# A change to a kernel

A Trainium2 kernel in Tile. Each change is traced through the code before it is run; then its result is given, and at the end why.

## The inputs

The reference program's inputs, by name, type and shape:

~~~text
x: float32 [4, 512, 256]
ctx_1024: float32 [4, 1024, 256]
mask_1x1xSxS2_ik0: int32 [1, 1, 512, 1024]
L0_attn_w_qkv: float32 [256, 3072]
L0_attn_w_o: float32 [1024, 256]
L0_attn_log_p: float32 [16, 1, 1]
L0_attn_log_a: float32 [16, 1, 1]
L0_attn_w1: float32 [32, 32]
L0_attn_b1: float32 [32]
L0_attn_w2: float32 [32, 16]
L0_attn_b2: float32 [16]
L0_xattn_Wq: float32 [256, 256]
L0_xattn_Wk: float32 [256, 256]
L0_xattn_Wv: float32 [256, 256]
L0_xattn_Wo: float32 [256, 256]
L0_xattn_bo: float32 [256]
L0_ffn_Wq: float32 [256, 512]
L0_ffn_Wk: float32 [256, 512]
L0_ffn_Ws: float32 [256, 40]
L0_ffn_Wd: float32 [256, 40]
L0_ffn_Wv: float32 [5, 256, 64]
L0_ffn_Wo: float32 [5, 64, 256]
L1_attn_W_qkv: float32 [768, 256]
L1_attn_W_o: float32 [256, 256]
L1_xattn_w_q: float32 [256, 256]
L1_xattn_b_q: float32 [256]
L1_xattn_w_k: float32 [256, 256]
L1_xattn_b_k: float32 [256]
L1_xattn_w_v: float32 [256, 256]
L1_xattn_b_v: float32 [256]
L1_xattn_w_o: float32 [256, 256]
L1_xattn_b_o: float32 [256]
L1_ffn_gate_w: float32 [32, 256]
L1_ffn_gate_bias: float32 [32]
L1_ffn_w_gate: float32 [32, 128, 256]
L1_ffn_w_up: float32 [32, 128, 256]
L1_ffn_w_down: float32 [32, 256, 128]
L1_ffn_sh_gate: float32 [256, 256]
L1_ffn_sh_up: float32 [256, 256]
L1_ffn_sh_down: float32 [256, 256]
~~~

## The kernel

This version passes the check below. Parts that the changes do not touch are left out, as marked.

~~~python
from contextlib import ExitStack
import numpy as np
import concourse.bass as bass
import concourse.tile as tile
from concourse import mybir
from concourse.masks import make_identity
F32 = mybir.dt.float32
BF16 = mybir.dt.bfloat16
I32 = mybir.dt.int32
AF = mybir.ActivationFunctionType
ALU = mybir.AluOpType
AX = mybir.AxisListType
PSUM = bass.MemoryType.PSUM
P = 128
B, S, D = 4, 512, 256
NT = B * S // P
TB = S // P
SC = 1024
H = 16
FH, FE, FD = 8, 5, 64
E, NX = 32, 34
EPS = 1e-5
BIG = -float(2 ** 30)
NEG = -1e30
class Ctx:
    pass
def t_(pool, shape, dtype, tag, bufs=None):
    return pool.tile(list(shape), dtype, name=tag, tag=tag, bufs=bufs)
def layernorm_T(k, work, b, xnT):
    nc = k.nc
    mv = t_(work, [P, TB, 2], F32, "ln_mv", 2)
    for i in range(TB):
        st = t_(work, [P, 6], F32, "ln_st", 2)
        nc.vector.bn_stats(out=st, in_=k.x[:, b * TB + i, :])
        nc.vector.bn_aggr(out=mv[:, i, :], in_=st)
    rstd = t_(work, [P, TB], F32, "ln_rstd", 2)
    nc.vector.tensor_scalar(rstd, mv[:, :, 1], EPS, None, ALU.add)
    nc.gpsimd.tensor_tensor(rstd, rstd, k.mhalf[:, 0:TB], ALU.pow)
    for i in range(TB):
        xn = t_(work, [P, D], F32, "ln_xn", 2)
        nc.vector.tensor_scalar(
            xn, k.x[:, b * TB + i, :], mv[:, i, 0:1], rstd[:, i : i + 1], ALU.subtract, ALU.mult
        )
        tp = k.ps()
        for c in range(2):
            nc.tensor.transpose(tp[:, c * P : (c + 1) * P], xn[:, c * P : (c + 1) * P], k.ident)
        nc.scalar.copy(
            xnT[:, :, i * P : (i + 1) * P], tp[:, 0:256].rearrange("p (c t) -> p c t", c=2)
        )
def proj(k, out, lhsT, rhs, start=True, stop=True):
    for c in range(2):
        k.nc.tensor.matmul(
            out, lhsT=lhsT(c), rhs=rhs(c), start=start and c == 0, stop=stop and c == 1
        )
def add_to_x(k, tok, y):
    k.nc.vector.tensor_tensor(k.x[:, tok, :], k.x[:, tok, :], y, ALU.add)
def l0_attn(k, a):
    nc = k.nc
    with ExitStack() as ctx:
        wp = ctx.enter_context(k.tc.tile_pool(name="a0_w", bufs=1))
        work = ctx.enter_context(k.tc.tile_pool(name="a0_work", bufs=1))
        k.big = ctx.enter_context(k.tc.tile_pool(name="a0_big", bufs=2, space=PSUM))
        k.small = ctx.enter_context(k.tc.tile_pool(name="a0_small", bufs=4, space=PSUM))
        k.ps = lambda: t_(k.small, [P, 512], F32, "small")
        wqk = t_(wp, [P, 2, 2, 8, P], F32, "wqk")
# ... lines 66 to 80 left out
        wo = t_(wp, [P, 8, D], F32, "wo")
# ... lines 82 to 87 left out
        nc.scalar.activation(sq, sq, AF.Ln, bias=k.one[:, 0:1])
# ... lines 89 to 91 left out
        nc.scalar.activation(ker, ker, AF.Ln, bias=k.one[:, 0:1], scale=sp[:, 1:2])
# ... lines 93 to 130 left out
def l0_attn_block(k, work, b, ib, qk, v, w):
    nc = k.nc
    w1s, w1k, w2, b1, ker, kerm, wo = w
# ... lines 134 to 170 left out
    nmax = t_(work, [P, 16], F32, "nmax", 2)
# ... lines 172 to 197 left out
    den = t_(work, [P, 16], F32, "den", 2)
# ... lines 199 to 241 left out
    add_to_x(k, b * TB + ib, y[:, :D])
def heads16(k, work, prep, nk, y_rows, causal=False, mask_q=None, mask_kT=None):
    nc = k.nc
    nh, nkb = nk // 512, nk // P
    n, ng = nkb, 4 * B
    ahead = n + 2
    batch, mx, pts, avs, uns, tps, oTs = {}, {}, {}, {}, {}, {}, {}
    def scores(g, s):
        b, c = divmod(g, 4)
        qT, kT, _ = batch[b]
        qb, kh = divmod(s, nh)
        if s == 0:
            mx[g] = t_(work, [P, TB, nh, 4], F32, "mx", 3)
        w = (qb + 1) * P if causal else 512
        ps = [k.ps() for _ in range(4)]
        for h in range(4):
            nc.tensor.matmul(
                ps[h][:, :w],
                lhsT=qT[h * 32 : h * 32 + 32, c, qb * P : (qb + 1) * P],
                rhs=kT[h * 32 : h * 32 + 32, c, kh * 512 : kh * 512 + w],
                start=True, stop=not causal, tile_position=(h * 32, 0),
            )
        if causal:
            for h in range(4):
                nc.tensor.matmul(
                    ps[h][:, w - P : w], lhsT=k.identb, rhs=k.ahead, start=False, stop=True
                )
        for h in range(4):
            to = mx[g][:, qb, kh, h : h + 1]
            if mask_q is None:
                nc.vector.tensor_reduce(to, ps[h][:, :w], AX.X, ALU.max)
            else:
                junk = t_(work, [P, 512], BF16, "junk", 2)
                nc.vector.tensor_tensor_reduce(
                    out=junk, in0=ps[h], in1=mask_q[:, qb, kh * 512 : kh * 512 + 512],
                    scale=1.0, scalar=-3.0e38, op0=ALU.add, op1=ALU.max, accum_out=to,
                )
    def fold(g):
        b, c = divmod(g, 4)
        qT = batch[b][0]
# ... lines 282 to 289 left out
        tp = k.ps()
# ... lines 291 to 295 left out
    def attend(g, kb):
        b, c = divmod(g, 4)
        qT, kT, _ = batch[b]
# ... lines 299 to 301 left out
        ps = [k.ps() for _ in range(4)]
# ... lines 303 to 315 left out
        pT = t_(work, [P, 4, 512], F32, "pT", 3)
        for h in range(4):
            nc.scalar.activation(pT[:, h, :w], ps[h][:, :w], AF.Exp)
        pts[g, kb] = pT
    def output(g, kb):
        b, c = divmod(g, 4)
        v = batch[b][2]
        q0 = kb * P if causal else 0
        pT = pts.pop((g, kb))
        if kb == 0:
            avs[g] = t_(k.avp, [P, 512], F32, "av")
        for h in range(4):
            nc.tensor.matmul(
                avs[g][h * 32 : h * 32 + 32, q0:],
                lhsT=v[:, kb, (c * 4 + h) * 32 : (c * 4 + h) * 32 + 32],
                rhs=pT[:, h, : S - q0], start=kb == 0, stop=kb == nkb - 1,
                tile_position=(0, h * 32),
            )
        if kb == nkb - 1:
            uns[g] = t_(work, [P, 512], F32, "un", 2)
            nc.scalar.copy(uns[g], avs.pop(g))
    def divide(g):
        un = uns.pop(g)
        tp = k.ps()
        for qb in range(TB):
            nc.tensor.transpose(tp[:, qb * P : (qb + 1) * P], un[:, qb * P : (qb + 1) * P], k.ident)
        tp = tp.rearrange("p (x e) -> p x e", e=32)
        rec = t_(work, [P, 16, 1], F32, "rec", 2)
        nc.vector.reciprocal(rec, tp[:, :, 16:17])
        on = t_(work, [P, 16, 32], F32, "on", 2)
        nc.vector.tensor_tensor(on, tp, rec.to_broadcast([P, 16, 32]), ALU.mult)
        tps[g] = on
    def turn(g):
        b, c = divmod(g, 4)
        on = tps.pop(g)
        tp = k.ps()
        for qb in range(TB):
            nc.tensor.transpose(
                tp[:, qb * P : (qb + 1) * P],
                on[:, qb * 4 : qb * 4 + 4, :].rearrange("p h e -> p (h e)"), k.ident,
            )
        if c == 0:
            oTs[b] = t_(work, [P, 4, S], F32, "oT", 2)
        nc.scalar.copy(oTs[b][:, c, :], tp)
    def rows(b):
        oT = oTs.pop(b)
        for i in range(TB):
            y_rows(b, i, oT[:, :, i * P : (i + 1) * P])
    todo = {}
    def at(t, f, *x):
        todo.setdefault(t, []).append((f, x))
    def begin(b):
        qT, kT, v, units = prep(b)
        batch[b] = qT, kT, v
        return units
    with k.tc.manual_schedule(engines={mybir.EngineType.PE}):
        for u in begin(0):
            u()
        for g in range(ng):
            at(g * n - 1, fold, g)
            at((g + 1) * n + 1, divide, g)
            at((g + 1) * n + 2, turn, g)
            if g % 4 == 3:
                at((g + 1) * n + 3, rows, g // 4)
        for b in range(1, B):
            t0, t1 = (b - 1) * 4 * n + 1, b * 4 * n - ahead
            def spread(b=b, t0=t0, t1=t1):
                units = begin(b)
                for i, u in enumerate(units):
                    at(t0 + i * (t1 - t0) // len(units), u)
            at(t0 - 1, spread)
        for t in range(-ahead, ng * n + 4):
            if 0 <= t < ng * n:
                attend(*divmod(t, n))
            for f, x in todo.pop(t, ()):
                f(*x)
            if t + ahead < ng * n:
                scores(*divmod(t + ahead, n))
            if 1 <= t <= ng * n:
                output(*divmod(t - 1, n))
def pools16(k, ctx, name):
    wp = ctx.enter_context(k.tc.tile_pool(name=name + "_w", bufs=1))
    work = ctx.enter_context(k.tc.tile_pool(name=name + "_work", bufs=1))
    ring = ctx.enter_context(k.tc.tile_pool(name=name + "_ring", bufs=7, space=PSUM))
    k.avp = ctx.enter_context(k.tc.tile_pool(name=name + "_av", bufs=1, space=PSUM))
    k.ps = lambda: t_(ring, [P, 512], F32, "ps")
    return wp, work
def padded_v(k, wp, nb):
    out = []
    for i in range(2):
        v = t_(wp, [P, nb, 512], F32, f"v{i}")
        ve = v.rearrange("p b (h e) -> p (b h) e", e=32)
        k.nc.gpsimd.memset(ve[:, :, 17:32], 0.0)
        k.nc.gpsimd.memset(ve[:, :, 16:17], 1.0)
        out.append(v)
    return out
def heads_of(v, e):
    return v.rearrange("p a (h e) -> p a h e", e=e)
def pools(k, ctx, name):
    wp = ctx.enter_context(k.tc.tile_pool(name=name + "_w", bufs=1))
    work = ctx.enter_context(k.tc.tile_pool(name=name + "_work", bufs=1))
    k.big = ctx.enter_context(k.tc.tile_pool(name=name + "_big", bufs=3, space=PSUM))
    k.small = ctx.enter_context(k.tc.tile_pool(name=name + "_small", bufs=2, space=PSUM))
    k.ps = lambda: t_(k.small, [P, 512], F32, "small")
    return wp, work
def load(k, wp, a, name, dtype=F32, eng=None):
    w = t_(wp, a[name].shape, dtype, name)
    (eng or k.nc.sync).dma_start(out=w, in_=a[name])
    return w
def xattn(k, a, pre, masked):
    nc = k.nc
    with ExitStack() as ctx:
        wp, work = pools16(k, ctx, pre)
        wq, wk, wv, wo, bqk = (
            load(k, wp, a, pre + n) for n in ("wq", "wk", "wv", "wo", "bqk")
        )
        bv = load(k, wp, a, pre + "bv") if masked else None
        vs = padded_v(k, wp, SC // P)
        mask_q = mask_kT = None
        scale = t_(wp, [P, S], F32, "scale")
        if masked:
            mask_q, mask_kT = masks(k, wp, work, a, scale)
        else:
            nc.gpsimd.memset(scale, 0.25)
        def prep(b):
            cT = t_(work, [P, 2, SC], F32, "cT", 1)
            nc.sync.dma_start(out=cT, in_=a["ctxT"][:, b])
            xnT = t_(work, [P, 2, S], F32, "xnT", 2)
            kT = t_(work, [P, 4, SC], F32, "kT", 2)
            v = vs[b % 2]
            qT = t_(work, [P, 4, S], F32, "qT", 2)
            def keys(c, n):
                ps = k.ps()
                proj(
                    k, ps, lambda i: wk[:, i, c * P : (c + 1) * P],
                    lambda i: cT[:, i, n * 512 : (n + 1) * 512],
                )
                nc.scalar.activation(
                    kT[:, c, n * 512 : (n + 1) * 512], ps, AF.Identity, bias=bqk[:, 4 + c : 5 + c]
                )
            def values(kb):
                ps = k.ps()
                for j in range(2):
                    proj(
                        k, ps[:, j * D : (j + 1) * D],
                        lambda i: cT[:, i, (kb + j) * P : (kb + j + 1) * P], lambda i: wv[:, i, :],
                    )
                to = heads_of(v[:, kb : kb + 2, :], 32)[:, :, :, 0:16]
                of = heads_of(ps.rearrange("p (a c) -> p a c", a=2), 16)
                if masked:
                    for j in range(2):
                        nc.vector.tensor_tensor(
                            to[:, j], of[:, j], bv.rearrange("p (h e) -> p h e", e=16), ALU.add
                        )
                else:
                    nc.vector.tensor_copy(to, of)
            def queries(c):
                ps = k.ps()
                proj(k, ps, lambda i: wq[:, i, c * P : (c + 1) * P], lambda i: xnT[:, i, :])
                nc.vector.scalar_tensor_tensor(
                    qT[:, c, :], ps, bqk[:, c : c + 1], scale, ALU.add, ALU.mult
                )
            units = [lambda: layernorm_T(k, work, b, xnT)]
            units += [lambda c=c, n=n: keys(c, n) for c in range(4) for n in range(2)]
            units += [lambda kb=kb: values(kb) for kb in range(0, SC // P, 2)]
            units += [lambda c=c: queries(c) for c in range(4)]
            return qT, kT, v, units
        def y_rows(b, i, oT):
            y = k.ps()
            for c in range(4):
                nc.tensor.matmul(y[:, :D], lhsT=oT[:, c, :], rhs=wo[:, c, :], start=c == 0, stop=c == 3)
            add_to_x(k, b * TB + i, y[:, :D])
        heads16(k, work, prep, SC, y_rows, mask_q=mask_q, mask_kT=mask_kT)
def masks(k, wp, work, a, scale):
    nc = k.nc
# ... lines 491 to 495 left out
    for i in range(TB):
        mi = t_(work, [P, SC], I32, "mi", 1)
        nc.sync.dma_start(out=mi, in_=a["mask_q"][:, i, :])
        nc.vector.tensor_scalar(mask_q[:, i, :], mi, 0.0, None, ALU.is_equal)
    nc.vector.tensor_reduce(none, mask_q, AX.X, ALU.min)
    nc.vector.tensor_scalar(none, none, -BIG, BIG, ALU.mult, ALU.add)
    for i in range(TB):
        nc.vector.tensor_scalar(mask_q[:, i, :], mask_q[:, i, :], none[:, i : i + 1], None, ALU.mult)
    for i in range(0, SC // P, 2):
        mi = t_(work, [P, 2, S], I32, "mi", 1)
        nc.scalar.dma_start(out=mi, in_=a["mask_kT"][:, i : i + 2, :])
        nc.vector.tensor_scalar(mask_kT[:, i : i + 2, :], mi, 0.0, None, ALU.is_equal)
    ps = k.ps()
    for i in range(SC // P):
        nc.tensor.matmul(ps, lhsT=ones, rhs=mask_kT[:, i, :], start=i == 0, stop=i == SC // P - 1)
    nc.vector.tensor_scalar(scale, ps, SC - 0.5, 0.25, ALU.is_lt, ALU.mult)
    big = t_(work, [P, 1, S], F32, "un", 2)
    nc.vector.tensor_scalar(big[:, 0, :], scale, 4.0 * BIG, None, ALU.mult)
    nc.vector.tensor_tensor(mask_kT, mask_kT, big.to_broadcast([P, SC // P, S]), ALU.mult)
    return mask_q, mask_kT
def l0_xattn(k, a):
    xattn(k, a, "l0x_", False)
def l1_xattn(k, a):
    xattn(k, a, "l1x_", True)
def l1_attn(k, a):
    nc = k.nc
    with ExitStack() as ctx:
        wp, work = pools16(k, ctx, "l1a")
        wqk, wv, wo, tab, one16 = (
            load(k, wp, a, "l1a_" + n) for n in ("wqk", "wv", "wo", "tab", "one16")
        )
        vs = padded_v(k, wp, TB)
        def prep(b):
            xnT = t_(work, [P, 2, S], F32, "xnT", 2)
            qk = [t_(work, [P, 4, S], F32, n, 2) for n in ("qT", "kT")]
            v = vs[b % 2]
            def turned(side, c):
                t = t_(work, [P, 2, 512], F32, "rope", 2)
                for n in range(2):
                    ps = k.ps()
                    proj(
                        k, ps, lambda i: wqk[:, i, side, n, c * P : (c + 1) * P],
                        lambda i: xnT[:, i, :],
                    )
                    nc.vector.tensor_tensor(t[:, n], ps, tab[:, side, n], ALU.mult)
                if side == 0:
                    nc.gpsimd.tensor_tensor(qk[0][:, c, :], t[:, 0], t[:, 1], ALU.add)
                else:
                    nc.vector.scalar_tensor_tensor(
                        qk[1][:, c, :], t[:, 0], one16[:, 0:1], t[:, 1], ALU.add, ALU.add
                    )
            def values(i):
                ps = k.ps()
                for j in range(2):
                    proj(
                        k, ps[:, j * D : (j + 1) * D],
                        lambda c: xnT[:, c, (i + j) * P : (i + j + 1) * P], lambda c: wv[:, c, :],
                    )
                nc.scalar.copy(
                    heads_of(v[:, i : i + 2, :], 32)[:, :, :, 0:16],
                    heads_of(ps.rearrange("p (a c) -> p a c", a=2), 16),
                )
            units = [lambda: layernorm_T(k, work, b, xnT)]
            units += [lambda c=c, s=s: turned(s, c) for c in range(4) for s in range(2)]
            units += [lambda i=i: values(i) for i in range(0, TB, 2)]
            return qk[0], qk[1], v, units
        def y_rows(b, i, oT):
            y = k.ps()
            for c in range(4):
                nc.tensor.matmul(y[:, :D], lhsT=oT[:, c, :], rhs=wo[:, c, :], start=c == 0, stop=c == 3)
            add_to_x(k, b * TB + i, y[:, :D])
        heads16(k, work, prep, S, y_rows, causal=True)
def top2(k, work, g):
    nc = k.nc
    n = g.shape[1]
    shape = [P, n, FE, FE]
    this, other = g.unsqueeze(3).to_broadcast(shape), g.unsqueeze(2).to_broadcast(shape)
    beats = t_(work, shape, F32, "beats", 2)
    nc.vector.tensor_tensor(beats, other, this, ALU.is_gt)
    ties = t_(work, shape, F32, "ties", 2)
    nc.vector.tensor_tensor(ties, other, this, ALU.is_equal)
    before = k.before5.rearrange("p (a b) -> p a b", a=FE).unsqueeze(1).to_broadcast(shape)
    nc.gpsimd.tensor_tensor(ties, ties, before, ALU.mult)
    nc.gpsimd.tensor_tensor(beats, beats, ties, ALU.add)
    m = t_(work, [P, n, FE], F32, "top2", 2)
    nc.vector.tensor_reduce(m, beats, AX.X, ALU.add)
    nc.vector.tensor_scalar(m, m, 1.5, None, ALU.is_lt)
    return m
def l0_ffn(k, a):
    nc = k.nc
    with ExitStack() as ctx:
        wp, work = pools(k, ctx, "l0f")
        wqk, wg, wo = (load(k, wp, a, "l0f_" + n) for n in ("wqk", "wg", "wo"))
        k.before5 = load(k, wp, a, "before5")
        for b in range(B):
            xnT = t_(work, [P, 2, S], F32, "xnT", 2)
            layernorm_T(k, work, b, xnT)
            qT = t_(work, [P, 4, S], F32, "qT", 2)
            kT = t_(work, [P, 4, S], F32, "kT", 2)
            for c in range(4):
                ps = t_(k.big, [P, 2, 512], F32, "big")
                for side in range(2):
                    proj(
                        k, ps[:, side, :], lambda i: wqk[:, i, side, c * P : (c + 1) * P],
                        lambda i: xnT[:, i, :],
                    )
                nc.scalar.mul(qT[:, c, :], ps[:, 0, :], 0.125)
                nc.vector.tensor_copy(kT[:, c, :], ps[:, 1, :])
            v = t_(work, [P, TB, FH * FD], F32, "v", 2)
            sel = []
            for i in range(TB):
                ps = t_(k.small, [P, 512], F32, "small")
                proj(
                    k, ps[:, :400], lambda c: xnT[:, c, i * P : (i + 1) * P], lambda c: wg[:, c, :]
                )
                gx = t_(work, [P, 400], F32, "gx", 2)
                nc.scalar.copy(gx, ps[:, :400])
                m = t_(work, [P, 16, FE], F32, "sel", 6)
                nc.gpsimd.tensor_copy(m, top2(k, work, gx[:, :80].rearrange("p (h e) -> p h e", e=FE)))
                sel.append(m)
                sg = t_(work, [P, FH, FE], F32, "sg", 2)
                nc.scalar.activation(
                    sg, gx[:, :40].rearrange("p (h e) -> p h e", e=FE), AF.Sigmoid
                )
                nc.gpsimd.tensor_tensor(sg, sg, m[:, :FH], ALU.mult)
                shape = [P, FH, FD, FE]
                t = t_(work, shape, F32, "mix", 2)
                xv = gx[:, 80:].rearrange("p (e d) -> p d e", e=FE)
                for h in range(FH):
                    nc.gpsimd.tensor_tensor(
                        t[:, h], xv, sg[:, h : h + 1, :].to_broadcast([P, FD, FE]), ALU.mult
                    )
                nc.vector.tensor_reduce(
                    v[:, i, :].rearrange("p (h d) -> p h d", h=FH), t, AX.X, ALU.add
                )
            for i in range(TB):
                l0_ffn_rows(k, work, b, i, qT, kT, v, sel[i], wo)
def l0_ffn_rows(k, work, b, i, qT, kT, v, m, wo):
    nc = k.nc
    nmax = t_(work, [P, FH], F32, "nmax", 2)
    den = t_(work, [P, FH], F32, "den", 2)
    pT = t_(work, [P, FH, TB, P], F32, "pT", 2)
    for c in range(4):
        ps = t_(k.big, [P, 2, 512], F32, "big")
        for r in range(2):
            rows = slice(r * 64, r * 64 + 64)
            nc.tensor.matmul(
                ps[:, r, :], lhsT=qT[rows, c, i * P : (i + 1) * P], rhs=kT[rows, c, :],
                start=True, stop=True,
            )
        nc.vector.tensor_reduce(nmax[:, c * 2 : c * 2 + 2], ps, AX.X, ALU.max, negate=True)
        for r in range(2):
            h = c * 2 + r
            pr = t_(work, [P, 512], F32, "pr", 3)
            nc.scalar.activation(
                pr, ps[:, r, :], AF.Exp, bias=nmax[:, h : h + 1], accum_out=den[:, h : h + 1]
            )
            tp = t_(k.small, [P, 512], F32, "small")
            for j in range(TB):
                nc.tensor.transpose(tp[:, j * P : (j + 1) * P], pr[:, j * P : (j + 1) * P], k.ident)
            to = pT[:, h].rearrange("p j q -> p (j q)")
            if r:
                nc.scalar.copy(to, tp)
            else:
                nc.vector.tensor_copy(to, tp)
    av = t_(k.small, [P, 512], F32, "small")
    for h in range(FH):
        for j in range(TB):
            nc.tensor.matmul(
                av[:, h * FD : (h + 1) * FD], lhsT=pT[:, h, j, :], rhs=v[:, j, h * FD : (h + 1) * FD],
                start=j == 0, stop=j == TB - 1,
            )
    rec = t_(work, [P, FH, 1], F32, "rec", 2)
    nc.vector.reciprocal(rec[:, :, 0], den)
    o = t_(work, [P, FH, FD], F32, "o", 2)
    nc.vector.tensor_tensor(
        o, av.rearrange("p (h d) -> p h d", h=FH), rec.to_broadcast([P, FH, FD]), ALU.mult
    )
    t = t_(work, [P, FE, FD, FH], F32, "mix", 2)
    for e in range(FE):
        nc.gpsimd.tensor_tensor(
            t[:, e], o.rearrange("p h d -> p d h"),
            m[:, FH:, e : e + 1].rearrange("p h x -> p x h").to_broadcast([P, FD, FH]), ALU.mult,
        )
    z = t_(work, [P, 384], F32, "z", 2)
    nc.vector.tensor_reduce(
        z[:, : FE * FD].rearrange("p (e d) -> p e d", e=FE), t, AX.X, ALU.add
    )
    tp = t_(k.small, [P, 512], F32, "small")
    for c in range(3):
        n = min(P, FE * FD - c * P)
        nc.tensor.transpose(tp[:n, c * P : (c + 1) * P], z[:, c * P : c * P + n], k.ident)
    zT = t_(work, [P, 3, P], F32, "zT", 2)
    nc.scalar.copy(zT[:, 0:2, :], tp[:, :256].rearrange("p (c t) -> p c t", c=2))
    nc.scalar.copy(zT[:64, 2, :], tp[:64, 256:384])
    y = t_(k.small, [P, 512], F32, "small")
    for c in range(3):
        n = min(P, FE * FD - c * P)
        nc.tensor.matmul(y[:, :D], lhsT=zT[:n, c, :], rhs=wo[:n, c, :], start=c == 0, stop=c == 2)
    add_to_x(k, b * TB + i, y[:, :D])
def l1_ffn(k, a):
    nc = k.nc
    with ExitStack() as ctx:
        wp, work = pools(k, ctx, "l1f")
        dp = ctx.enter_context(k.tc.tile_pool(name="l1f_dram", bufs=1, space=bass.MemoryType.DRAM))
        gw, gb, before8 = (load(k, wp, a, "l1f_" + n) for n in ("gw", "gb", "before8"))
        xnT = t_(wp, [P, B, 2, S], F32, "xnT_all")
        w = []
        for e in range(NX):
            we = t_(wp, [P, 768], F32, f"w{e}")
            (nc.sync, nc.scalar)[e % 2].dma_start(out=we, in_=a["l1f_w"][e])
            w.append(we)
        for b in range(B):
            layernorm_T(k, work, b, xnT[:, b])
        comb = t_(dp, [E, B * S], F32, "comb")
        with k.tc.tile_pool(name="router", bufs=1) as rp:
            router(k, rp, xnT, gw, gb, before8, comb)
        for b in range(B):
            acc = t_(k.big, [P, 2, 512], F32, "big")
            for e in range(NX):
                ps = t_(k.big, [P, 2, 512], F32, "big")
                for n in range(2):
                    proj(
                        k, ps[:, n, :], lambda c: w[e][:, n * 256 + c * P : n * 256 + c * P + P],
                        lambda c: xnT[:, b, c, :],
                    )
                s = t_(work, [P, 512], F32, "silu", 2)
                nc.scalar.activation(s, ps[:, 0, :], AF.Silu)
                g = t_(work, [P, 512], F32, "gu", 3)
                nc.vector.tensor_tensor(g, ps[:, 1, :], s, ALU.mult)
                if e < E:
                    cb = t_(work, [P, 512], F32, "cb", 4)
                    nc.sync.dma_start(
                        out=cb, in_=comb[e : e + 1, b * S : (b + 1) * S].to_broadcast([P, S])
                    )
                    nc.gpsimd.tensor_tensor(g, g, cb, ALU.mult)
                for n in range(2):
                    nc.tensor.matmul(
                        acc[:, n, :], lhsT=w[e][:, 512 + n * P : 512 + (n + 1) * P], rhs=g,
                        start=e == 0, stop=e == NX - 1,
                    )
            yT = t_(work, [P, 2, 512], F32, "yT", 2)
            nc.scalar.copy(yT, acc)
            for i in range(TB):
                tp = t_(k.small, [P, 512], F32, "small")
                for n in range(2):
                    nc.tensor.transpose(
                        tp[:, n * P : (n + 1) * P], yT[:, n, i * P : (i + 1) * P], k.ident
                    )
                add_to_x(k, b * TB + i, tp[:, :D])
def router(k, rp, xnT, gw, gb, before8, comb):
    nc = k.nc
    G = 8
    sc = t_(rp, [P, NT, E], F32, "sc")
    for t in range(NT):
        ps = t_(k.small, [P, 512], F32, "small")
        proj(
            k, ps[:, :E], lambda c: xnT[:, t // TB, c, (t % TB) * P : (t % TB + 1) * P],
            lambda c: gw[:, c, :],
        )
        nc.scalar.activation(sc[:, t, :], ps[:, :E], AF.Sigmoid)
    sb = t_(rp, [P, NT, E], F32, "sb")
    nc.vector.tensor_tensor(sb, sc, gb.unsqueeze(1).to_broadcast([P, NT, E]), ALU.add)
    s4 = sb.rearrange("p t (g x) -> p (t g) x", x=4)
    hi = t_(rp, [P, NT * G, 2], F32, "hi")
    nc.vector.tensor_tensor(hi, s4[:, :, 0:2], s4[:, :, 2:4], ALU.max)
    lo = t_(rp, [P, NT * G, 2], F32, "lo")
    nc.vector.tensor_tensor(lo, s4[:, :, 0:2], s4[:, :, 2:4], ALU.min)
    first = t_(rp, [P, NT * G], F32, "first")
    nc.vector.tensor_tensor(first, hi[:, :, 0], hi[:, :, 1], ALU.max)
    second = t_(rp, [P, NT * G], F32, "second")
    nc.vector.tensor_tensor(second, hi[:, :, 0], hi[:, :, 1], ALU.min)
    l1 = t_(rp, [P, NT * G], F32, "l1")
    nc.vector.tensor_tensor(l1, lo[:, :, 0], lo[:, :, 1], ALU.max)
    nc.vector.tensor_tensor(second, second, l1, ALU.max)
    gs = t_(rp, [P, NT, G], F32, "gs")
    nc.vector.tensor_tensor(gs.rearrange("p t g -> p (t g)"), first, second, ALU.add)
    shape = [P, NT, G, G]
    this, other = gs.unsqueeze(3).to_broadcast(shape), gs.unsqueeze(2).to_broadcast(shape)
    beats = t_(rp, shape, F32, "gbeats")
    nc.vector.tensor_tensor(beats, other, this, ALU.is_gt)
    ties = t_(rp, shape, F32, "gties")
    nc.vector.tensor_tensor(ties, other, this, ALU.is_equal)
    before = before8.rearrange("p (a b) -> p a b", a=G).unsqueeze(1).to_broadcast(shape)
    nc.vector.tensor_tensor(ties, ties, before, ALU.mult)
    nc.vector.tensor_tensor(beats, beats, ties, ALU.add)
    gm = t_(rp, [P, NT * G, 1], F32, "gm")
    nc.vector.tensor_reduce(gm[:, :, 0], beats.rearrange("p t a b -> p (t a) b"), AX.X, ALU.add)
    nc.vector.tensor_scalar(gm, gm, 3.5, None, ALU.is_lt)
    nc.vector.tensor_tensor(s4, s4, gm.to_broadcast([P, NT * G, 4]), ALU.mult)
    rest = t_(rp, [P, NT, E], F32, "rest")
    for t in range(NT):
        m8 = t_(rp, [P, 8], F32, "m8", 2)
        nc.vector.max(m8, sb[:, t, :])
        nc.vector.match_replace(
            out=rest[:, t, :], in_to_replace=m8, in_values=sb[:, t, :], imm_value=NEG
        )
    nc.vector.tensor_tensor(rest, rest, sb, ALU.not_equal)
    nc.vector.tensor_tensor(rest, rest, sc, ALU.mult)
    tot = t_(rp, [P, NT, 1], F32, "tot")
    nc.vector.tensor_reduce(tot[:, :, 0], rest, AX.X, ALU.add)
    nc.vector.tensor_scalar(tot, tot, 1e-20, None, ALU.add)
    nc.vector.reciprocal(tot, tot)
    nc.vector.tensor_tensor(rest, rest, tot.to_broadcast([P, NT, E]), ALU.mult)
    nc.vector.tensor_scalar(rest, rest, 2.5, None, ALU.mult)
    cT = t_(rp, [E, B * S], F32, "cT")
    for b in range(B):
        tp = t_(k.small, [P, 512], F32, "small")
        for i in range(TB):
            nc.tensor.transpose(tp[:E, i * P : (i + 1) * P], rest[:, b * TB + i, :], k.ident)
        nc.scalar.copy(cT[:, b * S : (b + 1) * S], tp[:E, :])
    nc.sync.dma_start(out=comb, in_=cT)
LAYERS = [l0_attn, l0_xattn, l0_ffn, l1_attn, l1_xattn, l1_ffn]
def body(tc, a, out, upto=99):
# ... lines 810 to 812 left out
    with ExitStack() as ctx:
        const = ctx.enter_context(tc.tile_pool(name="const", bufs=1))
        k.const = const
        k.x = t_(const, [P, NT, D], F32, "x")
        nc.sync.dma_start(out=k.x, in_=a["x"])
        k.ident = t_(const, [P, P], F32, "ident")
        make_identity(nc, k.ident)
        k.one = t_(const, [P, 1], F32, "one")
        nc.gpsimd.memset(k.one, 1.0)
        k.mhalf = t_(const, [P, NT], F32, "mhalf")
        nc.gpsimd.memset(k.mhalf, -0.5)
        k.identb = t_(const, [P, P], BF16, "identb")
        nc.vector.tensor_copy(k.identb, k.ident)
        k.ahead = t_(const, [P, P], BF16, "ahead")
        nc.gpsimd.memset(k.ahead, 0.0)
        nc.gpsimd.affine_select(
            out=k.ahead, in_=k.ahead, compare_op=ALU.is_ge, fill=BIG, base=0,
            pattern=[[-1, P]], channel_multiplier=1,
        )
        k.behind = t_(const, [P, P], BF16, "behind")
        nc.gpsimd.memset(k.behind, 0.0)
        nc.gpsimd.affine_select(
            out=k.behind, in_=k.behind, compare_op=ALU.is_ge, fill=BIG, base=0,
            pattern=[[1, P]], channel_multiplier=-1,
        )
        k.m4 = []
        for i in range(2):
            m4 = t_(const, [P, TB, 4, 32], F32, f"m4_{i}")
            nc.gpsimd.memset(m4, 0.0)
            k.m4.append(m4)
        for f in LAYERS[:upto]:
            f(k, a)
        nc.sync.dma_start(out=out, in_=k.x)
def block_diag(w, n):
    r, c = w.shape
    out = np.zeros((n * r, n * c), w.dtype)
    for i in range(n):
        out[i * r : i * r + r, i * c : i * c + c] = w
    return out
def chunks(w):
    return w.reshape(-1, P, w.shape[-1]).transpose(1, 0, 2)
def pad_heads(w):
    w = w.reshape(-1, H, 16)
    return np.concatenate([w, np.zeros_like(w)], 2).reshape(-1, H * 32)
def lay_out(i):
    f = np.float32
    a = {}
    a["x"] = i["x"].reshape(NT, P, D).transpose(1, 0, 2)
    w = i["L0_attn_w_qkv"]
    wqk = w[:, :2048].reshape(D, 2, 4, 4, 2, 32).transpose(0, 1, 4, 2, 3, 5).reshape(D, 2048)
    a["l0a_wqk"] = chunks(wqk).reshape(P, 2, 2, 8, P)
    a["l0a_wv"] = chunks(w[:, 2048:])
    inv = f(1.0) / f(10000.0) ** (np.arange(0, 64, 2, dtype=f) / f(64))
    ang = np.outer(np.arange(S, dtype=f), inv).astype(f)
    a["l0a_cs"] = np.stack([np.tile(np.cos(ang).T, (4, 1)), np.tile(np.sin(ang).T, (4, 1))], 1)
# ... lines 868 to 871 left out
    a["l0a_b1"] = np.tile(i["L0_attn_b1"], 4)[:, None]
    a["l0a_pab"] = np.stack(
        [np.tile(i[n].reshape(-1), 8) for n in ("L0_attn_log_p", "L0_attn_log_a", "L0_attn_b2")], 1
# ... lines 875 to 887 left out
    for pre, (name, bq, bk, bo) in pads.items():
        for n in "qk":
            a[pre + "w" + n] = chunks(pad_heads(i[name + n].T))
        a[pre + "wv"] = chunks(i[name + "v"].T)
        wo = pad_heads(i[name + "o"]).T.copy()
        wo[16] = bo
        a[pre + "wo"] = chunks(wo)
        bk_ = pad_heads(bk[None]).reshape(H, 32)
        bk_[:, 16] = 1.0
        cols = [pad_heads(bq[None]).reshape(4, P).T, bk_.reshape(4, P).T]
        a[pre + "bqk"] = np.concatenate(cols, 1)
    a["l1x_bv"] = np.tile(i["L1_xattn_b_v"][None], (P, 1))
# ... lines 900 to 905 left out
    both = np.stack([eo, eo[:, :, ::-1]], 1).reshape(2, 2, D, D)
    wqk = np.stack([np.stack([pad_heads(both[s, n].T) for n in range(2)], 1) for s in range(2)], 1)
    a["l1a_wqk"] = wqk.reshape(2, P, 2, 2, 512).transpose(1, 0, 2, 3, 4)
    a["l1a_wv"] = chunks(w[512:].T)
    a["l1a_wo"] = chunks(pad_heads(i["L1_attn_W_o"]).T)
# ... lines 911 to 914 left out
    tab = np.tile(tab, (1, 4, 1)).transpose(1, 0, 2)
    a["l1a_tab"] = np.stack([tab * f(0.25), tab], 1)
    a["l1a_one16"] = np.tile(one16[0], 4)[:, None]
    wqk = np.stack([i["L0_ffn_Wq"], i["L0_ffn_Wk"]], 1)
    a["l0f_wqk"] = wqk.reshape(2, P, 2, 512).transpose(1, 0, 2, 3)
    wx = i["L0_ffn_Wv"].transpose(1, 0, 2).reshape(D, FE * FD)
    a["l0f_wg"] = chunks(np.concatenate([i["L0_ffn_Ws"], i["L0_ffn_Wd"], wx], 1))
    wo = np.zeros((384, D), f)
    wo[: FE * FD] = i["L0_ffn_Wo"].reshape(FE * FD, D)
    a["l0f_wo"] = chunks(wo)
    a["before5"] = np.tile(np.tril(np.ones((FE, FE), f), -1).reshape(1, -1), (P, 1))
    a["l1f_gw"] = chunks(i["L1_ffn_gate_w"].T)
    a["l1f_gb"] = np.tile(i["L1_ffn_gate_bias"][None], (P, 1))
    a["l1f_before8"] = np.tile(np.tril(np.ones((8, 8), f), -1).reshape(1, -1), (P, 1))
    gu, dn = [], []
    for n in ("gate", "up"):
        we = np.concatenate([i["L1_ffn_w_" + n], i["L1_ffn_sh_" + n].reshape(2, P, D)])
        gu.append(we.reshape(NX, P, 2, P).transpose(0, 3, 2, 1).reshape(NX, P, 256))
    dn = np.concatenate(
        [i["L1_ffn_w_down"].transpose(0, 2, 1), i["L1_ffn_sh_down"].T.reshape(2, P, D)]
    )
    a["l1f_w"] = np.concatenate([*gu, dn], 2)
    return {n: np.ascontiguousarray(v) for n, v in a.items()}
def build(nc, arrays, upto=99):
    a = {
        n: nc.dram_tensor(f"in_{n}", v.shape, mybir.dt.from_np(v.dtype), kind="ExternalInput").ap()
        for n, v in arrays.items()
    }
    out = nc.dram_tensor("out_0", (P, NT, D), F32, kind="ExternalOutput").ap()
    with tile.TileContext(nc) as tc:
        body(tc, a, out, upto)
def kernel(**inputs):
    import concourse.bacc as bacc
    from concourse.bass_utils import run_bass_kernel_spmd
    arrays = lay_out({n: np.asarray(v) for n, v in inputs.items()})
    nc = bacc.Bacc("TRN2", target_bir_lowering=False, num_devices=1)
    build(nc, arrays)
    r = run_bass_kernel_spmd(nc, [{f"in_{n}": v for n, v in arrays.items()}], core_ids=[0])
    y = np.asarray(r.results[0]["out_0"])
    return y.transpose(1, 0, 2).reshape(B, S, D)
~~~

## The check

Each version is built for the chip and then run in the instruction-level simulator with its race detector on. The run must end, and the outputs must be finite and agree with the reference within bounds. A version can fail by a data race, a semaphore race, a deadlock, NaN or inf, wrong values, a read of memory that it has not written, or a refusal by the build. The simulator fills memory that was never written with NaN and refuses most reads of bytes that still belong to an earlier tile. Tile gives a tile its slot at its first write; tiles of one tag take their slots in the order in which the code first writes them, while other ready work may be reordered; a deadlock over slots is found when the kernel is built.

## Change 1, to the kernel above

~~~diff
--- before.py
+++ after.py
@@ -584,115 +584,185 @@
 def l0_ffn(k, a):
     nc = k.nc
     with ExitStack() as ctx:
-        wp, work = pools(k, ctx, "l0f")
+        wp, work = pools16(k, ctx, "l0f")
         wqk, wg, wo = (load(k, wp, a, "l0f_" + n) for n in ("wqk", "wg", "wo"))
         k.before5 = load(k, wp, a, "before5")
-        for b in range(B):
+        batch, prs, dens, pts, avs, uns, os_, zs, zts = ({} for _ in range(9))
+        def prep(b):
             xnT = t_(work, [P, 2, S], F32, "xnT", 2)
-            layernorm_T(k, work, b, xnT)
             qT = t_(work, [P, 4, S], F32, "qT", 2)
             kT = t_(work, [P, 4, S], F32, "kT", 2)
-            for c in range(4):
-                ps = t_(k.big, [P, 2, 512], F32, "big")
-                for side in range(2):
-                    proj(
-                        k, ps[:, side, :], lambda i: wqk[:, i, side, c * P : (c + 1) * P],
-                        lambda i: xnT[:, i, :],
-                    )
-                nc.scalar.mul(qT[:, c, :], ps[:, 0, :], 0.125)
-                nc.vector.tensor_copy(kT[:, c, :], ps[:, 1, :])
             v = t_(work, [P, TB, FH * FD], F32, "v", 2)
-            sel = []
-            for i in range(TB):
-                ps = t_(k.small, [P, 512], F32, "small")
+            lg = t_(work, [P, TB * 16, FE], F32, "lg", 2)
+            xv = t_(work, [P, TB, FE * FD], F32, "xv", 1)
+            sg = t_(work, [P, TB, FH, FE], F32, "sg", 1)
+            sel = t_(work, [P, TB * 16, FE], F32, "sel", 2)
+            batch[b] = qT, kT, v, sel
+            def gates(i):
+                ps = k.ps()
                 proj(
                     k, ps[:, :400], lambda c: xnT[:, c, i * P : (i + 1) * P], lambda c: wg[:, c, :]
                 )
-                gx = t_(work, [P, 400], F32, "gx", 2)
-                nc.scalar.copy(gx, ps[:, :400])
-                m = t_(work, [P, 16, FE], F32, "sel", 6)
-                nc.gpsimd.tensor_copy(m, top2(k, work, gx[:, :80].rearrange("p (h e) -> p h e", e=FE)))
-                sel.append(m)
-                sg = t_(work, [P, FH, FE], F32, "sg", 2)
+                nc.scalar.copy(
+                    lg[:, i * 16 : (i + 1) * 16, :], ps[:, :80].rearrange("p (h e) -> p h e", e=FE)
+                )
+                nc.scalar.copy(xv[:, i, :], ps[:, 80:400])
+            def select():
                 nc.scalar.activation(
-                    sg, gx[:, :40].rearrange("p (h e) -> p h e", e=FE), AF.Sigmoid
-                )
-                nc.gpsimd.tensor_tensor(sg, sg, m[:, :FH], ALU.mult)
-                shape = [P, FH, FD, FE]
-                t = t_(work, shape, F32, "mix", 2)
-                xv = gx[:, 80:].rearrange("p (e d) -> p d e", e=FE)
-                for h in range(FH):
+                    sg.rearrange("p i h e -> p i (h e)"),
+                    lg.rearrange("p (i h) e -> p i (h e)", i=TB)[:, :, :40], AF.Sigmoid,
+                )
+                nc.gpsimd.tensor_copy(sel, top2(k, work, lg))
+                nc.gpsimd.tensor_tensor(
+                    sg.rearrange("p i h e -> p i (h e)"), sg.rearrange("p i h e -> p i (h e)"),
+                    sel.rearrange("p (i h) e -> p i (h e)", i=TB)[:, :, :40], ALU.mult,
+                )
+            def values(i):
+                t = t_(work, [P, FE, FH, FD], F32, "mix", 3)
+                for e in range(FE):
                     nc.gpsimd.tensor_tensor(
-                        t[:, h], xv, sg[:, h : h + 1, :].to_broadcast([P, FD, FE]), ALU.mult
+                        t[:, e],
+                        xv[:, i, e * FD : (e + 1) * FD].unsqueeze(1).to_broadcast([P, FH, FD]),
+                        sg[:, i, :, e : e + 1].to_broadcast([P, FH, FD]), ALU.mult,
                     )
                 nc.vector.tensor_reduce(
-                    v[:, i, :].rearrange("p (h d) -> p h d", h=FH), t, AX.X, ALU.add
-                )
-            for i in range(TB):
-                l0_ffn_rows(k, work, b, i, qT, kT, v, sel[i], wo)
-def l0_ffn_rows(k, work, b, i, qT, kT, v, m, wo):
-    nc = k.nc
-    nmax = t_(work, [P, FH], F32, "nmax", 2)
-    den = t_(work, [P, FH], F32, "den", 2)
-    pT = t_(work, [P, FH, TB, P], F32, "pT", 2)
-    for c in range(4):
-        ps = t_(k.big, [P, 2, 512], F32, "big")
-        for r in range(2):
-            rows = slice(r * 64, r * 64 + 64)
-            nc.tensor.matmul(
-                ps[:, r, :], lhsT=qT[rows, c, i * P : (i + 1) * P], rhs=kT[rows, c, :],
-                start=True, stop=True,
+                    v[:, i, :], t.rearrange("p e h d -> p (h d) e"), AX.X, ALU.add
+                )
+            def gate():
+                for i in range(TB):
+                    gates(i)
+                select()
+                for i in range(TB):
+                    values(i)
+            def heads(c, side):
+                ps = k.ps()
+                proj(k, ps, lambda i: wqk[:, i, side, c * P : (c + 1) * P], lambda i: xnT[:, i, :])
+                if side == 0:
+                    nc.scalar.mul(qT[:, c, :], ps, 0.125)
+                else:
+                    nc.vector.tensor_copy(kT[:, c, :], ps)
+            units = [lambda: layernorm_T(k, work, b, xnT), gate]
+            return units + [lambda c=c, s=s: heads(c, s) for c in range(4) for s in range(2)]
+        def scores(t, c):
+            b, i = divmod(t, TB)
+            qT, kT, _, _ = batch[b]
+            if c == 0:
+                dens[t] = t_(work, [P, FH], F32, "den", 3)
+            nmax = t_(work, [P, 2], F32, "nmax", 4)
+            ps = [k.ps() for _ in range(2)]
+            for r in range(2):
+                rows = slice(r * 64, r * 64 + 64)
+                nc.tensor.matmul(
+                    ps[r], lhsT=qT[rows, c, i * P : (i + 1) * P], rhs=kT[rows, c, :],
+                    start=True, stop=True,
+                )
+            prs[t, c] = t_(work, [P, 2, 512], F32, "pr", 3)
+            for r in range(2):
+                h = c * 2 + r
+                nc.vector.tensor_reduce(nmax[:, r : r + 1], ps[r], AX.X, ALU.max, negate=True)
+                nc.scalar.activation(
+                    prs[t, c][:, r], ps[r], AF.Exp, bias=nmax[:, r : r + 1],
+                    accum_out=dens[t][:, h : h + 1],
+                )
+        def turn(t, c):
+            pr = prs.pop((t, c))
+            pT = pts[t, c] = t_(work, [P, 2, TB, P], F32, "pT", 3)
+            for r in range(2):
+                tp = k.ps()
+                for j in range(TB):
+                    nc.tensor.transpose(
+                        tp[:, j * P : (j + 1) * P], pr[:, r, j * P : (j + 1) * P], k.ident
+                    )
+                to = pT[:, r].rearrange("p j q -> p (j q)")
+                if r or c % 2:
+                    nc.scalar.copy(to, tp)
+                else:
+                    nc.vector.tensor_copy(to, tp)
+        def output(t, c):
+            b, i = divmod(t, TB)
+            v = batch[b][2]
+            pT = pts.pop((t, c))
+            if c == 0:
+                avs[t] = t_(k.avp, [P, 512], F32, "av")
+            for j in range(TB):
+                for r in range(2):
+                    h = c * 2 + r
+                    nc.tensor.matmul(
+                        avs[t][r * 64 : r * 64 + 64, c * P : (c + 1) * P],
+                        lhsT=v[:, j, h * FD : (h + 1) * FD], rhs=pT[:, r, j, :],
+                        start=j == 0, stop=j == TB - 1, tile_position=(0, r * 64),
+                    )
+            if c == 3:
+                uns[t] = t_(work, [P, 512], F32, "un", 2)
+                nc.scalar.copy(uns[t], avs.pop(t))
+        def divide(t):
+            b, i = divmod(t, TB)
+            m = batch[b][3][:, i * 16 + FH : i * 16 + 16, :]
+            un = uns.pop(t)
+            tp = k.ps()
+            for c in range(4):
+                nc.tensor.transpose(tp[:, c * P : (c + 1) * P], un[:, c * P : (c + 1) * P], k.ident)
+            rec = t_(work, [P, FH, 1], F32, "rec", 2)
+            nc.vector.reciprocal(rec[:, :, 0], dens.pop(t))
+            o = t_(work, [P, FH, FD], F32, "o", 2)
+            nc.vector.tensor_tensor(
+                o, tp.rearrange("p (h d) -> p h d", h=FH), rec.to_broadcast([P, FH, FD]), ALU.mult
             )
-        nc.vector.tensor_reduce(nmax[:, c * 2 : c * 2 + 2], ps, AX.X, ALU.max, negate=True)
-        for r in range(2):
-            h = c * 2 + r
-            pr = t_(work, [P, 512], F32, "pr", 3)
-            nc.scalar.activation(
-                pr, ps[:, r, :], AF.Exp, bias=nmax[:, h : h + 1], accum_out=den[:, h : h + 1]
+            w = t_(work, [P, FE, FH, FD], F32, "mix", 3)
+            for e in range(FE):
+                nc.gpsimd.tensor_tensor(
+                    w[:, e], o, m[:, :, e : e + 1].to_broadcast([P, FH, FD]), ALU.mult
+                )
+            z = zs[t] = t_(work, [P, FE * FD], F32, "z", 2)
+            nc.vector.tensor_reduce(
+                z.rearrange("p (e d) -> p e d", e=FE), w.rearrange("p e h d -> p e d h"), AX.X, ALU.add
             )
-            tp = t_(k.small, [P, 512], F32, "small")
-            for j in range(TB):
-                nc.tensor.transpose(tp[:, j * P : (j + 1) * P], pr[:, j * P : (j + 1) * P], k.ident)
-            to = pT[:, h].rearrange("p j q -> p (j q)")
-            if r:
-                nc.scalar.copy(to, tp)
-            else:
-                nc.vector.tensor_copy(to, tp)
-    av = t_(k.small, [P, 512], F32, "small")
-    for h in range(FH):
-        for j in range(TB):
-            nc.tensor.matmul(
-                av[:, h * FD : (h + 1) * FD], lhsT=pT[:, h, j, :], rhs=v[:, j, h * FD : (h + 1) * FD],
-                start=j == 0, stop=j == TB - 1,
-            )
-    rec = t_(work, [P, FH, 1], F32, "rec", 2)
-    nc.vector.reciprocal(rec[:, :, 0], den)
-    o = t_(work, [P, FH, FD], F32, "o", 2)
-    nc.vector.tensor_tensor(
-        o, av.rearrange("p (h d) -> p h d", h=FH), rec.to_broadcast([P, FH, FD]), ALU.mult
-    )
-    t = t_(work, [P, FE, FD, FH], F32, "mix", 2)
-    for e in range(FE):
-        nc.gpsimd.tensor_tensor(
-            t[:, e], o.rearrange("p h d -> p d h"),
-            m[:, FH:, e : e + 1].rearrange("p h x -> p x h").to_broadcast([P, FD, FH]), ALU.mult,
-        )
-    z = t_(work, [P, 384], F32, "z", 2)
-    nc.vector.tensor_reduce(
-        z[:, : FE * FD].rearrange("p (e d) -> p e d", e=FE), t, AX.X, ALU.add
-    )
-    tp = t_(k.small, [P, 512], F32, "small")
-    for c in range(3):
-        n = min(P, FE * FD - c * P)
-        nc.tensor.transpose(tp[:n, c * P : (c + 1) * P], z[:, c * P : c * P + n], k.ident)
-    zT = t_(work, [P, 3, P], F32, "zT", 2)
-    nc.scalar.copy(zT[:, 0:2, :], tp[:, :256].rearrange("p (c t) -> p c t", c=2))
-    nc.scalar.copy(zT[:64, 2, :], tp[:64, 256:384])
-    y = t_(k.small, [P, 512], F32, "small")
-    for c in range(3):
-        n = min(P, FE * FD - c * P)
-        nc.tensor.matmul(y[:, :D], lhsT=zT[:n, c, :], rhs=wo[:n, c, :], start=c == 0, stop=c == 2)
-    add_to_x(k, b * TB + i, y[:, :D])
+        def experts(t):
+            z = zs.pop(t)
+            tp = k.ps()
+            for c in range(3):
+                n = min(P, FE * FD - c * P)
+                nc.tensor.transpose(tp[:n, c * P : (c + 1) * P], z[:, c * P : c * P + n], k.ident)
+            zT = zts[t] = t_(work, [P, 3, P], F32, "zT", 2)
+            nc.scalar.copy(zT[:, 0:2, :], tp[:, :256].rearrange("p (c t) -> p c t", c=2))
+            nc.scalar.copy(zT[:64, 2, :], tp[:64, 256:384])
+        def rows(t):
+            zT = zts.pop(t)
+            y = k.ps()
+            for c in range(3):
+                n = min(P, FE * FD - c * P)
+                nc.tensor.matmul(
+                    y[:, :D], lhsT=zT[:n, c, :], rhs=wo[:n, c, :], start=c == 0, stop=c == 2
+                )
+            add_to_x(k, t, y[:, :D])
+        todo = {}
+        def at(s, f, *x):
+            todo.setdefault(s, []).append((f, x))
+        n = NT * 4
+        with k.tc.manual_schedule(engines={mybir.EngineType.PE}):
+            for f in prep(0):
+                f()
+            for t in range(NT):
+                at(t * 4 + 7, divide, t)
+                at(t * 4 + 13, experts, t)
+                at(t * 4 + 15, rows, t)
+            for b in range(1, B):
+                def spread(b=b):
+                    for i, f in enumerate(prep(b)):
+                        at((b - 1) * 16 + 5 + i, f)
+                at((b - 1) * 16 + 4, spread)
+            for s in range(n + 14):
+                if s < n:
+                    scores(*divmod(s, 4))
+                for f, x in todo.pop(s, ()):
+                    f(*x)
+                if 2 <= s < n + 2:
+                    output(*divmod(s - 2, 4))
+                if 1 <= s < n + 1:
+                    turn(*divmod(s - 1, 4))
+            for s in sorted(todo):
+                for f, x in todo[s]:
+                    f(*x)
 def l1_ffn(k, a):
     nc = k.nc
     with ExitStack() as ctx:
~~~

### Trace

1. The diff has one hunk, all of it in `l0_ffn`; `l0_ffn_rows` is folded in.
 - `pools` becomes `pools16`: PSUM ring tag `ps` with 7 bufs, tag `av` with 1 buf.
 - `prep(b)`: tiles xnT, qT, kT, v, lg, sel (2 bufs each) and xv, sg (1 buf each). The gate is batched over four token blocks, and `top2` runs with n=64.
 - `values`: tag `mix` with 3 bufs, layout e,h,d, reduced into v.
 - `scores`, `turn`, `output`: pr 3, pT 3, den 3, nmax 4. The value product is now transposed into `av`, using column tiles 0 and 64.
 - `divide`, `experts`, `rows`: un, o, z (320 wide), zT.
 - A step loop places PE work under `manual_schedule`.

2. PSUM space. The ring holds seven tiles of 512 fp32 and `av` holds one, each one bank, so 8 banks in all. `k.big` and `k.small` are not used by the new body, and `l1_ffn` later calls `pools` itself. Space in PSUM closes.

3. SBUF space, in bytes per partition.
 - Const tiles: x 16384, ident 512, three bf16 tiles 768, m4 4096, one and mhalf 96. Sum 21856.
 - Weights: 8192+3200+3072+128 = 14592.
 - Work: ln tags 2240, xnT 8192, qT 16384, kT 16384, v 16384, lg 2560, xv 5120, sg 640, sel 2560.
 - `top2` tags: beats and ties 2×6400 each = 25600, top2 2560.
 - Rest: mix 3×10240 = 30720, den and nmax 224, pr 12288, pT 12288, un 4096, rec 64, o 4096, z 2560, zT 3072.
 - Work sums to 168032. The total is 204480 against the about 208 KiB that the Trainium skill's SBUF page gives as usable, leaving about 8 KiB. Part of `body` is left out (810 to 812), ahead of the const pool.

4. Step arithmetic. n=64 and s runs 0..77. At s=0, `scores(0,0)` runs. At s=1, `scores(0,1)` then `turn(0,0)`. At s=2, `scores(0,2)`, `output(0,0)`, `turn(0,1)`. Does `output` pop a pT that exists? `output(s-2)` needs the `turn` issued at step s-1, so yes. A middle trip: s=21 runs scores(5,1), output(4,3), turn(5,0). `output(t,3)` falls at 4t+5 and `divide` at 4t+7, so `uns[t]` exists. The last entry is `rows(15)` at 75, below 78. No dictionary key is missed.

5. Preparation order. `spread` for b sits at 16(b-1)+4 and queues ten units at 16(b-1)+5 to +14. `scores` for batch b begins at 16b, so every qT and kT slice is written first. For b=3, units run at 37..46 and scores start at 48. Adding to `todo` while iterating touches only later steps, since the current list was popped.

6. Can a two-buffer tile of batch b-2 still be needed when batch b is prepared at 16b-12? qT and kT: last scores at 16(b-2)+15 = 16b-17. v: last output at 16(b-2)+17 = 16b-15. sel: `divide(4(b-2)+3)` at 16(b-2)+19 = 16b-13. All precede 16b-12, sel by one step. xv and sg with one buffer are consumed by `values` of the same unit. These close on the counts.

7. Slot cycles. pr(s) needs pr(s-3), read by `turn` at step s-2. pT made at step s needs the one made at s-3, read by `output` at s-2. den(t) at 4t needs den(t-3), read at 4t-5. z(t) at 4t+7 needs z(t-2), read by experts at 4t+5. zT(t) at 4t+13 needs zT(t-2), read at 4t+7. un(t) at 4t+5 needs un(t-2), read at 4t-1. `av` for t is first written at 4t+2, after the `scalar.copy(uns[t], avs.pop(t))` of t-1 traced at 4t+1.

8. Could the PE order block on the ring? Each `ps` tile is drained by ACT or DVE work whose slots depend only on earlier PE work, by step 7. The longest chain is the `divide` tile: o slot, then pool multiplies, mix slot, reduce, z slot, then `experts` of t-2, which is earlier. mix tiles of `values` for b+1 come at step 16b+6 and `divide` at 16b+7. `values` waits on gates traced just before and on v of b-1, last read at 16b+1. No backward edge exists.

9. Accumulation bits in `av`. For fixed c the j loop alternates r=0 (partitions 0-63) and r=1 (64-127). Does the second `start=True` clear the first group? The PSUM page of the Trainium skill limits the clear to bank × quadrants written: quadrants 0,1 against 2,3. At c=1 the start clears bits over columns of c=0 as well, but those groups have ended and data stays. Different column tiles may access the same bank at once. lhsT is `[128, 64]` and out is `[64, 128]` with `tile_position=(0, r * 64)`, matching the output's start partition.

10. Row tiles in `scores`: rows 0-63 and 64-127 write `ps[0]` and `ps[1]`, two live tiles and so two banks. DVE reduces `ps[r]` and ACT then reads it, ordered through nmax. The `ps` tiles are fully written, 512 columns.

11. Layout of the output. `av[r*64+d, c*128+q]` transposed gives `tp[q, c*128+r*64+d]`, and h=2c+r makes that h*64+d. The rearrange `p (h d)` fits. rhs `pT[:, r, j, :]` has keys of block j on partitions, and so does `v[:, j]`. The denominators sit at h=2c+r in `dens[t]`, all eight written before 4t+7.

12. Gate layout. lg rows i*16..i*16+15 hold 80 values; `"p (i h) e -> p i (h e)"[:, :, :40]` selects heads 0-7, the old `gx[:, :40]`. `m = sel[:, i*16+8 : i*16+16, :]` is the old `m[:, FH:]`. xv is e-major, as `wx` is built (`FE * FD`), so slice e*64..e*64+63 is expert e. The sum over e in `t.rearrange("p e h d -> p (h d) e")` merges h stride 64 with d stride 1, giving 512×5 into v's 512. The result equals the old mix.

13. Operand legality. GpSimd touches xv, sg, sel, o and mix, all SBUF; the PSUM reads are by ACT and DVE. The z reduce has free dims 5,64,8 with strides 512,1,64, three non-mergeable ones plus the partition. The SBUF page describes a 4-D tensor layout for operands, which covers it. `top2` compares 64×5×5, again three free dims.

14. Was narrowing z from 384 to 320 safe? In `experts`, c=2 takes n=64, so columns 256..319, exactly the end. `tp[:64, 256:384]` is written before `zT[:64, 2, :]` reads it, and `rows` uses `zT[:n]` with n=64. No unwritten byte is read.

15. Residual order. `rows(t)` adds to `k.x[:, t]` at 4t+15. `layernorm_T` for batch b reads tokens 4b..4b+3 at 16b-11, before their first add at 16b+15. Tokens coincide with t=b*TB+i. Local names `n`, `t` and `rows` inside the closures shadow without being read outside.

16. Weighing. No fault emerged on any schedule. The riskiest new access is the pair of interleaved groups in the single `av` bank, closed by `avs[t][r * 64 : r * 64 + 64, ...]` keeping them in separate quadrants. The one-step margin on sel is next, then the SBUF margin of about 8 KiB. The forecast is that the version passes.

Verdict before the run: it passes the check (chance of passing: 87 in 100).

### Result

The version passed the check. It also gave the right result on a Trainium2 chip.

## Why change 1 passed

A near version deadlocked:

~~~text
DeadlockException: Deadlock detected!
Tile ln_xn_16115 (needed by I-16116, InstTensorScalarPtr from kernel.py::41) is waiting for a slot of tag 'ln_xn' (without tag= or offset=, a tile's tag is its name) of pool 'l0f_work' (bufs=2); all of that tag's slots are held by ln_xn_16103, ln_xn_16109.
Tile sel_15280 (needed by I-15422, InstTensorCopy from kernel.py::615) is waiting for a slot of tag 'sel' (without tag= or offset=, a tile's tag is its name) of pool 'l0f_work' (bufs=2); all of that tag's slots are held by sel_14445, sel_14596.
If the tiles on a line above must be live at the same time, raise bufs= for their tag or give some of them another tag.
[cut]
~~~

From that version to this one:

~~~diff
--- before.py
+++ after.py
@@ -750,6 +750,6 @@
                 def spread(b=b):
                     for i, f in enumerate(prep(b)):
-                        at((b - 1) * 16 + 1 + i, f)
-                at((b - 1) * 16, spread)
+                        at((b - 1) * 16 + 5 + i, f)
+                at((b - 1) * 16 + 4, spread)
             for s in range(n + 14):
                 if s < n:
~~~

The fragile place is `sel`, two buffers per tag. Batch b takes the slot of batch b-2, whose last reader is `divide(4(b-2)+3)`, queued by `at(t * 4 + 7, divide, t)` at step 16b-13. `at((b - 1) * 16 + 5 + i, f)` puts `gate`, unit 1, at 16b-10, so the last reader is traced first.

In the near version, `at((b - 1) * 16 + 1 + i, f)` put `gate` at 16b-14. For b=2 that is step 18, while `divide(3)` falls at 19. The message shows this wait: `sel_15280`, written by an InstTensorCopy, with both slots held by `sel_14445` and `sel_14596`.

The closing edge is likely tag `mix`. `values` of batch 2 writes `mix` tiles that need `sg`, which is multiplied by the new `sel`. `divide(3)` reads the old `sel` only while writing its own `mix` tile, which comes later in that tag's order. The old `sel` then never frees. The `ln_xn` line is likely a later stall behind it.

The deciding rule is the stated slot order: tiles of one tag are first written in code order, so a slot's last reader must not depend on work behind the tile that waits for it. The code gives the step numbers.

The trace in hindsight. The forecast was right. Step 6 decided it: it counted the last `sel` reader at 16b-13, before the batch's preparation, and step 8 looked at the `mix` order and the ring. Step 16 is false in "The one-step margin on sel": step 16b-12 only runs `spread`, and `sel` is first written by `gate` at 16b-10, three steps after 16b-13. The SBUF sum of 204480 bytes recounts correctly. The pass settles the space doubt that step 3 left with the lines left out of `body`, and the chip run gave the right result with the interleaved `av` groups of step 9.

To carry over. When a hand-scheduled loop prepares a later batch into a two-buffer tag, compare the step of the first write with the step of the last read two batches back, and check whether that read also needs a slot of another tag that the new batch takes first.
